# A change to a kernel

A Trainium2 kernel in raw Bass. Each change is traced through the code before it is run; then its result is given, and at the end why.

## The inputs

The reference program's inputs, by name, type and shape:

~~~text
x: float32 [64, 64, 128]
ctx_1024: float32 [64, 64, 128]
mask_Bx1xSxS2_ik1: int32 [64, 1, 64, 64]
L0_xattn_Wq: float32 [128, 1024]
L0_xattn_bq: float32 [1024]
L0_xattn_Wk: float32 [128, 1024]
L0_xattn_bk: float32 [1024]
L0_xattn_Wv: float32 [128, 1024]
L0_xattn_bv: float32 [1024]
L0_xattn_Wu: float32 [1024, 128]
L0_xattn_bu: float32 [128]
L0_ffn_Wq: float32 [16, 8, 128]
L0_ffn_bq: float32 [16, 8]
L0_ffn_Wk: float32 [16, 8, 128]
L0_ffn_bk: float32 [16, 8]
L0_ffn_Wv: float32 [16, 8, 128]
L0_ffn_bv: float32 [16, 8]
L0_ffn_We: float32 [8, 128, 128]
L0_ffn_be: float32 [8, 128]
L0_ffn_Wsw: float32 [8, 128]
L0_ffn_bsw: float32 [8]
L0_ffn_gamma: float32 [128]
L0_ffn_beta: float32 [128]
L1_xattn_Wv: float32 [128, 128]
L1_xattn_bv: float32 [128]
L1_xattn_Wk: float32 [128, 128]
L1_xattn_bk: float32 [128]
L1_xattn_Wq: float32 [128, 128]
L1_xattn_bq: float32 [128]
L1_xattn_Wo: float32 [128, 128]
L1_xattn_bo: float32 [128]
L1_ffn_W_gate: float32 [128, 8]
L1_ffn_W_in: float32 [8, 128, 512]
L1_ffn_b_in: float32 [8, 512]
L1_ffn_W_out: float32 [8, 512, 128]
L1_ffn_b_out: float32 [8, 128]
~~~

## The kernel

This version passes the check below. Parts that the changes do not touch are left out, as marked.

~~~python
from contextlib import ExitStack
import concourse.bass as bass
from concourse import mybir
F32 = mybir.dt.float32
BF16 = mybir.dt.bfloat16
I32 = mybir.dt.int32
U32 = mybir.dt.uint32
ALU = mybir.AluOpType
ACT = mybir.ActivationFunctionType
AX = mybir.AxisListType
P = 128
BATCHES, SEQ, D = 64, 64, 128
TILES = BATCHES * SEQ // P
# ... lines 14 to 30 left out
class Tile:
# ... lines 32 to 35 left out
    def back(self, lag):
        at = self.at - lag
        groups = at // self.size
        return Tile(self.group + groups if groups else self.group, at % self.size, self.count, self.size)
# ... lines 40 to 47 left out
def over_tiles(eng, step, lag, count=TILES, size=2):
    first = (lag + 2 * size - 1) // size
    for s in range(first * size):
        step(Tile(s // size, s % size, count, size))
    with eng.Fori(first, count // size) as group:
        for at in range(size):
            step(Tile(group, at, count, size))
    for s in range(count, count + lag):
        step(Tile(s // size, s % size, count, size))
# ... lines 57 to 76 left out
def wide_attention(nc, dram, keep):
    ctx = ExitStack()
    with ctx:
# ... lines 80 to 111 left out
        up_ps = m.ps("up", [P, 512])
# ... lines 113 to 150 left out
        def _(sp):
# ... lines 152 to 169 left out
            def step(t):
                u = t.back(-2)
# ... lines 172 to 178 left out
        def _(pe):
# ... lines 180 to 213 left out
            def project_v(t, half):
                pe.wait_ge(q_done if half == 0 else k_done, t.index * 2 + 2)
                last = pe.matmul(proj_ps[half][:, :, :], xc_t[:, t.odd, 1, :], wv[:, half * 512:half * 512 + 512],
                                 start=True, stop=True)
                last.then_inc(v_filled, 1)
# ... lines 219 to 245 left out
            def up(t):
                pe.wait_ge(out_t_done, t.index + 1)
                wait(pe, x_done, t.index)
                for n in range(PAIRS * 2):
                    last = pe.matmul(up_ps[:, 0:D], out_t[:, t.odd, n // 2, n % 2, :, :], wu[:, n // 2, n % 2, :],
                                     start=(n == 0), stop=(n == PAIRS * 2 - 1))
                last.then_inc(up_done, 1)
            pe.wait_ge(bu_ready, 1)
            def step(t):
                now, one, two, three = t, t.back(1), t.back(2), t.back(3)
# ... lines 256 to 264 left out
                if one.live:
                    project_q(one, 1)
                    project_k(one, 1)
                    project_v(one, 0)
                if three.live:
                    up(three)
                if one.live:
                    project_v(one, 1)
                if now.live:
                    turn_in(now)
            over_tiles(pe, step, 3)
        @block.scalar
        def _(act):
# ... lines 278 to 292 left out
            def bring_v(t, half):
                act.wait_ge(v_filled, 2 * t.index + half + 1)
                if half == 0:
                    wait(act, mixed, t.index - 1)
                for b in range(PER_TILE):
                    for p in range(2):
                        frm = proj_ps[half][b * SEQ:(b + 1) * SEQ, :, :].rearrange(
                            "k (c p) (h d) -> k c p h d", p=2, h=2)[:, :, p, :, :]
                        last = act.copy(
                            v_block[p * SEQ:(p + 1) * SEQ, t.odd, b, 2 * half:2 * half + 2, :, p, :], frm)
                last.then_inc(v_done, 1)
# ... lines 304 to 313 left out
            def bring_in(t):
                act.wait_ge(turned_in, t.index + 1)
                wait(act, v_filled, 2 * t.index - 2)
                act.copy(xc_t[:, t.odd, :, :], norm_ps[:, 0:2 * P]).then_inc(xc_done, 1)
            def step(t):
                now, one, two, three = t, t.back(1), t.back(2), t.back(3)
# ... lines 320 to 327 left out
                if one.live:
                    bring_k(one, 1)
                    bring_v(one, 0)
                    bring_v(one, 1)
                if now.live:
                    bring_in(now)
            over_tiles(act, step, 3)
        @block.vector
        def _(dve):
# ... lines 337 to 354 left out
            def normalize(t):
                dve.wait_ge(rstd_done, t.index + 1)
                wait(dve, turned_in, t.index - 1)
                dve.tensor_scalar(xn[:, t.odd, :], x[:, t.index, :], mean_var[:, t.odd, 0:1],
                                  rstd[:, t.odd:t.odd + 1], ALU.subtract, ALU.mult).then_inc(xn_done, 1)
# ... lines 360 to 387 left out
            def step(t):
                now, one, two, three = t, t.back(1), t.back(2), t.back(3)
# ... lines 390 to 397 left out
                if now.live:
                    normalize(now)
# ... lines 400 to 404 left out
            over_tiles(dve, step, 3)
        @block.gpsimd
        def _(pool):
            pool.wait_ge(keep["ident_ready"], keep["ident_count"])
            pool.wait_ge(bu_ready, 1)
            def step(t):
                now, two = t, t.back(2)
# ... lines 412 to 423 left out
            over_tiles(pool, step, 2)
def routed_attention(nc, dram, keep):
    ctx = ExitStack()
    with ctx:
# ... lines 428 to 540 left out
        def _(pe):
# ... lines 542 to 612 left out
            def project_v(t):
                pe.wait_ge(qk_done, t.index + 1)
                pe.matmul(qkv_ps[:, 2, :], e_t[:, t.odd, :], w_t[:, 2, :], start=True, stop=True).then_inc(v_filled, 1)
            def step(t):
                now, one, two, three, four = t, t.back(1), t.back(2), t.back(3), t.back(4)
# ... lines 618 to 623 left out
                if four.live:
                    turn_hidden(four)
                if three.live:
                    turn_prob(three)
                if one.live:
                    project_v(one)
                if four.live:
                    experts(four, 0)
                if three.live:
                    mix(three)
                if four.live:
                    experts(four, 1)
                    count(four)
            over_tiles(pe, step, 4)
        @block.scalar
        def _(act):
# ... lines 640 to 670 left out
            def bring_in(t):
                act.wait_ge(e_turned, t.index + 1)
                wait(act, v_filled, t.index - 1)
                act.copy(e_t[:, t.odd, :], small_ps[:, 0:P]).then_inc(e_t_done, 1)
                act.copy(e_all[:, t.index, :], e_now[:, t.odd, :]).then_inc(e_kept, 1)
# ... lines 676 to 680 left out
            def bring_v(t):
                act.wait_ge(v_filled, t.index + 1)
                wait(act, mixed, t.index - 1)
                for b in range(PER_TILE):
                    for p in range(2):
                        frm = qkv_ps[b * SEQ:(b + 1) * SEQ, 2, :].rearrange("k (c p m) -> k c p m", p=2, m=2 * HD)[:, :, p, :]
                        last = act.copy(v_block[p * SEQ:(p + 1) * SEQ, t.odd, b, :, p, 0:2 * HD], frm)
                last.then_inc(v_done, 1)
            def step(t):
                now, one, three, four, five = t, t.back(1), t.back(3), t.back(4), t.back(5)
# ... lines 691 to 694 left out
                if five.live:
                    weigh(five)
                if four.live:
                    bring_hidden(four)
                if now.live:
                    bring_in(now)
                if three.live:
                    bring_prob(three)
                if four.live:
                    route_exp(four)
                if one.live:
                    bring_v(one)
            over_tiles(act, step, 5)
        @block.vector
        def _(dve):
# ... lines 710 to 735 left out
            def normalize(t):
                dve.wait_ge(rstd_done, t.index + 1)
                wait(dve, e_turned, t.index - 1)
                wait(dve, e_kept, t.index - 1)
                dve.tensor_scalar(e_now[:, t.odd, :], x[:, t.index, :], mean_var[:, t.odd, 0:1],
                                  rstd[:, t.odd:t.odd + 1], ALU.subtract, ALU.mult).then_inc(e_done, 1)
# ... lines 742 to 819 left out
            def step(t):
                now, two, four, five, six = t, t.back(2), t.back(4), t.back(5), t.back(6)
                if five.live:
                    admit(five)
                if now.live:
                    moments(now)
                if four.live:
                    take_hidden(four)
                if six.live:
                    finish_scale(six)
                if now.live:
                    normalize(now)
                if two.live:
                    mask(two)
                if four.live:
                    route(four)
                if five.live:
                    finish(five)
            over_tiles(dve, step, 6)
        @block.gpsimd
        def _(pool):
# ... lines 841 to 895 left out
            def step(t):
                now, one, two, four, five, six = t, t.back(1), t.back(2), t.back(4), t.back(5), t.back(6)
                if now.live:
                    scale_root(now)
                if four.live:
                    bias_hidden(four)
                if six.live:
                    finish(six)
                if one.live:
                    spread_q(one)
                if five.live:
                    bias_x(five)
                if two.live:
                    shift(two)
                if five.live:
                    scale_z_root(five)
            over_tiles(pool, step, 6)
def masked_attention(nc, dram, keep):
    ctx = ExitStack()
    with ctx:
# ... lines 916 to 961 left out
        prob_turned, prob_t_done, mixed = m.sem("prob_turned"), m.sem("prob_t_done"), m.sem("mixed")
        share_done, out_raw_done, out_done = m.sem("share_done"), m.sem("out_raw_done"), m.sem("out_done")
        out_turned, out_t_done, up_done, x_done = m.sem("out_turned"), m.sem("out_t_done"), m.sem("up_done"), m.sem("x_done")
        ctx_tiles = dram["ctx_1024"].rearrange("b s d -> (b s) d").rearrange("(t p) d -> t p d", p=P)
        block = ctx.enter_context(nc.Block())
        LOADS = 8
        @block.sync
        def _(sp):
            for n, name in enumerate(("Wq", "Wk", "Wv", "Wo")):
                sp.dma_start(w_in[:, n, :], dram[f"L1_xattn_{name}"]).then_inc(loaded, DMA)
            for to, name in ((bq, "bq"), (bk, "bk")):
                sp.dma_start(to[:, :], dram[f"L1_xattn_{name}"].rearrange("(e o) -> e o", o=1)).then_inc(loaded, DMA)
            for to, name in ((bv, "bv"), (bo, "bo")):
                sp.dma_start(to[:, :], dram[f"L1_xattn_{name}"].partition_broadcast(P)).then_inc(loaded, DMA)
            sp.dma_start(ctx_in[:, 0, :], ctx_tiles[0]).then_inc(ctx_loaded[0], DMA)
            sp.dma_start(ctx_in[:, 1, :], ctx_tiles[1]).then_inc(ctx_loaded[1], DMA)
            def step(t):
                u = t.back(-2)
                sp.wait_ge(turned_in, t.index + 1)
                sp.dma_start(ctx_in[:, u.odd, :], ctx_tiles[u.index]).then_inc(ctx_loaded[u.odd], DMA)
            with sp.Fori(0, TILES // 2 - 1) as group:
                step(Tile(group, 0))
                step(Tile(group, 1))
        @block.tensor
        def _(pe):
            pe.wait_ge(loaded, LOADS * DMA)
            for n in range(4):
                last = pe.transpose(turn_in_ps[:, n, :], w_in[:, n, :], ident[:, :])
            last.then_inc(w_turned, 1)
            pe.wait_ge(w_done, 1)
            pe.wait_ge(zeroed, 3)
            def scores(t):
                for b in range(PER_TILE):
                    pe.wait_ge(q_block_done[b], t.index + 1)
                wait(pe, masked, 2 * t.index)
                for b in range(PER_TILE):
                    for c in range(CHUNKS):
                        last = pe.matmul(score_ps[:, b, c * SEQ:(c + 1) * SEQ], q_block[:, t.odd, b, 2 * c:2 * c + 2, :],
                                         qk[:, t.odd, 1, b * SEQ:(b + 1) * SEQ], start=True, stop=True)
                last.then_inc(scored, 1)
            def turn_prob(t):
                pe.wait_ge(exp_done, t.index + 1)
                wait(pe, prob_t_done, t.index)
                for b in range(PER_TILE):
                    for c in range(PAIRS):
                        h = b * CHUNKS + 2 * c
                        last = pe.transpose(turn_ps[:, b, c * P:(c + 1) * P], expo[:, t.odd, h:h + 2, :], ident[:, :])
                last.then_inc(prob_turned, 1)
            def mix(t):
                pe.wait_ge(prob_t_done, t.index + 1)
                pe.wait_ge(v_done, t.index + 1)
                wait(pe, out_raw_done, t.index)
                for b in range(PER_TILE):
                    for c in range(PAIRS):
                        at = (b * PAIRS + c) * 2 * VCOL
                        last = pe.matmul(mix_ps[:, at:at + 2 * VCOL], prob_t[:, t.odd, b, c, :],
                                         v_block[:, t.odd, b, c, :, :], start=True, stop=True)
                last.then_inc(mixed, 1)
            def turn_out(t):
                pe.wait_ge(out_done, t.index + 1)
                wait(pe, x_done, t.index)
                pe.transpose(turn_in_ps[:, 2, :], out[:, t.odd, :], ident[:, :]).then_inc(out_turned, 1)
            def up(t):
                pe.wait_ge(out_t_done, t.index + 1)
                at = t.index + 6
                pe.wait_ge(xc_done, min(at, TILES) if isinstance(at, int) else at)
                pe.matmul(turn_in_ps[:, 3, :], out_t[:, t.odd, :], w_t[:, 3, :], start=True, stop=True).then_inc(up_done, 1)
            def turn_in(t):
                pe.wait_ge(xn_done, t.index + 1)
                pe.wait_ge(ctx_loaded[t.odd], (t.group + 1) * DMA)
                wait(pe, xc_done, t.index)
                wait(pe, x_done, t.index - 5)
                pe.transpose(turn_in_ps[:, 0, :], xn[:, t.odd, :], ident[:, :])
                pe.transpose(turn_in_ps[:, 1, :], ctx_in[:, t.odd, :], ident[:, :]).then_inc(turned_in, 1)
            def project_qk(t):
                pe.wait_ge(xc_done, t.index + 1)
                wait(pe, qk_done, t.index)
                pe.matmul(qk_ps[:, 0, :], w_t[:, 0, :], xc_t[:, t.odd, 0, :], start=True, stop=True)
                pe.matmul(qk_ps[:, 1, :], w_t[:, 1, :], xc_t[:, t.odd, 1, :], start=True, stop=True).then_inc(qk_filled, 1)
            def project_v(t):
# ... lines 1042 to 1050 stand in the diff
                    scores(two)
                if now.live:
                    turn_in(now)
                if five.live:
# ... lines 1055 to 1065 stand in the diff
            act.copy(w_t[:, :, :], turn_in_ps[:, :, :]).then_inc(w_done, 1)
            act.wait_ge(loaded, LOADS * DMA)
            act.wait_ge(zeroed, 3)
            def bring_out(t):
                act.wait_ge(out_turned, t.index + 1)
                wait(act, up_done, t.index - 1)
                act.copy(out_t[:, t.odd, :], turn_in_ps[:, 2, :]).then_inc(out_t_done, 1)
            def bring_prob(t):
                act.wait_ge(prob_turned, t.index + 1)
                wait(act, mixed, t.index - 1)
                act.copy(prob_t[:, t.odd, :, :, :], turn_ps[:, :, :]).then_inc(prob_t_done, 1)
            def exponent(t):
                act.wait_ge(shifted, t.index + 1)
                act.activation(expo[:, t.odd, :, :], expo[:, t.odd, :, :], ACT.Exp, scale=D ** -0.5).then_inc(exp_done, 1)
            def bring_in(t):
                act.wait_ge(turned_in, t.index + 1)
                wait(act, v_filled, t.index - 1)
                act.copy(xc_t[:, t.odd, :, :], turn_in_ps[:, 0:2, :]).then_inc(xc_done, 1)
            def bring_qk(t):
                act.wait_ge(qk_filled, t.index + 1)
                wait(act, scored, t.index - 1)
                for b in range(PER_TILE):
                    wait(act, q_block_done[b], t.index - 1)
                act.activation(qk[:, t.odd, 0, :], qk_ps[:, 0, :], ACT.Identity, bias=bq[:, :])
                act.activation(qk[:, t.odd, 1, :], qk_ps[:, 1, :], ACT.Identity, bias=bk[:, :]).then_inc(qk_done, 1)
            def bring_v(t):
                act.wait_ge(v_filled, t.index + 1)
                wait(act, mixed, t.index - 1)
                for b in range(PER_TILE):
                    for p in range(2):
                        frm = v_ps[b * SEQ:(b + 1) * SEQ, 0:D].rearrange("k (c p m) -> k c p m", p=2, m=2 * HD)[:, :, p, :]
                        last = act.copy(v_block[p * SEQ:(p + 1) * SEQ, t.odd, b, :, p, 0:2 * HD], frm)
                last.then_inc(v_done, 1)
            def step(t):
# ... lines 1100 to 1115 stand in the diff
            dve.memset(v_block[:, :, :, :, :, :], 0.0).then_inc(zeroed, 1)
            dve.wait_ge(zeroed, 1)
            for p in range(2):
                dve.memset(v_block[p * SEQ:(p + 1) * SEQ, :, :, :, p, 2 * HD:VCOL], 1.0).then_inc(zeroed, 1)
            dve.wait_ge(loaded, LOADS * DMA)
            dve.wait_ge(masks_done, 1)
            dve.wait_ge(keep["mask_loaded"], 2 * DMA)
            def moments(t):
                dve.bn_stats(stats[:, t.odd, :], x[:, t.index, :]).then_inc(stats_done, 1)
                dve.wait_ge(stats_done, t.index + 1)
                wait(dve, xn_done, t.index - 1)
                apart(dve)
                dve.bn_aggr(mean_var[:, t.odd, :], stats[:, t.odd, :]).then_inc(mean_done, 1)
                dve.wait_ge(mean_done, t.index + 1)
                wait(dve, rstd_done, t.index - 1)
                dve.tensor_scalar(var_eps[:, t.odd:t.odd + 1], mean_var[:, t.odd, 1:2], EPS, None,
                                  ALU.add).then_inc(var_done, 1)
            def normalize(t):
                dve.wait_ge(rstd_done, t.index + 1)
                wait(dve, turned_in, t.index - 1)
                dve.tensor_scalar(xn[:, t.odd, :], x[:, t.index, :], mean_var[:, t.odd, 0:1],
                                  rstd[:, t.odd:t.odd + 1], ALU.subtract, ALU.mult).then_inc(xn_done, 1)
            def mask(t):
                dve.wait_ge(scored, t.index + 1)
                dve.wait_ge(valid_done, t.index + 1)
                wait(dve, shifted, t.index - 1)
                for b in range(PER_TILE):
                    dve.scalar_tensor_tensor(
                        score[:, t.odd, b * CHUNKS:(b + 1) * CHUNKS, :],
                        score_ps[:, b, :].rearrange("p (c k) -> p c k", k=SEQ), 1e-20,
                        many(valid[:, t.odd, b, :], CHUNKS, 1), ALU.subtract, ALU.mult).then_inc(masked, 1)
                dve.wait_ge(masked, 2 * t.index + 2)
                dve.tensor_reduce(top[:, t.odd, :], score[:, t.odd, :, :], AX.X, ALU.max).then_inc(top_done, 1)
            def take_out(t):
                dve.wait_ge(mixed, t.index + 1)
                sums = mix_ps[:, 0:PER_TILE * PAIRS * 2 * VCOL].rearrange("p (b n m) -> p b n m", b=PER_TILE, m=VCOL)
                dve.reciprocal(share[:, t.odd, :, :], sums[:, :, :, 2 * HD:VCOL].rearrange("p b n o -> p b (n o)")).then_inc(share_done, 1)
                dve.wait_ge(share_done, t.index + 1)
                wait(dve, out_done, t.index - 1)
                for b in range(PER_TILE):
                    for h in range(2):
                        rows = slice(h * SEQ, (h + 1) * SEQ)
                        to = out_raw[b * SEQ:(b + 1) * SEQ, t.odd, :].rearrange("q (n h d) -> q n h d", h=2, d=HD)[:, :, h, :]
                        last = dve.tensor_tensor(to, sums[rows, b, :, h * HD:(h + 1) * HD],
                                                 many(share[rows, t.odd, b, :], HD), ALU.mult)
                last.then_inc(out_raw_done, 1)
            def residual(t):
                dve.wait_ge(up_done, t.index + 1)
                dve.wait_ge(x_biased, t.index + 1)
                dve.tensor_tensor(x[:, t.index, :], turn_in_ps[:, 3, :], x[:, t.index, :], ALU.add).then_inc(x_done, 1)
            def spread_q(t):
                dve.wait_ge(qk_done, t.index + 1)
                wait(dve, scored, t.index - 1)
                dve.tensor_tensor(q_block[:, t.odd, 1, :, :], many(qk[:, t.odd, 0, SEQ:P], HEADS, 1),
                                  many(head_of[:, :], SEQ), ALU.mult).then_inc(q_block_done[1], 1)
            def find_valid(t):
                wait(dve, masked, 2 * t.index - 2)
                dve.tensor_scalar(valid[:, t.odd, :, :].rearrange("p b k -> p (b k)"),
                                  keep["mask"][:, t.index, :], 0, None, ALU.not_equal).then_inc(valid_done, 1)
            def step(t):
                now, one, two, four, six = t, t.back(1), t.back(2), t.back(4), t.back(6)
                if now.live:
                    moments(now)
# ... lines 1179 to 1188 stand in the diff
                    mask(two)
            over_tiles(dve, step, 6)
        @block.gpsimd
        def _(pool):
            pool.memset(head_of[:, :], 1.0).then_inc(masks_filled, 1)
            pool.wait_ge(masks_filled, 1)
            pool.affine_select(out=head_of[:, :], in_=head_of[:, :], compare_op=ALU.is_ge, fill=0.0, base=0,
                               pattern=[[-HD, HEADS]], channel_multiplier=1).then_inc(masks_filled, 1)
            pool.wait_ge(masks_filled, 2)
            pool.affine_select(out=head_of[:, :], in_=head_of[:, :], compare_op=ALU.is_ge, fill=0.0, base=HD - 1,
                               pattern=[[HD, HEADS]], channel_multiplier=-1).then_inc(masks_done, 1)
            pool.wait_ge(masks_done, 1)
            pool.wait_ge(loaded, LOADS * DMA)
            def shift(t):
                pool.wait_ge(top_done, t.index + 1)
                wait(pool, prob_turned, t.index - 1)
                pool.tensor_tensor(expo[:, t.odd, :, :], score[:, t.odd, :, :], many(top[:, t.odd, :], SEQ),
                                   ALU.subtract).then_inc(shifted, 1)
            def spread_q(t):
                pool.wait_ge(qk_done, t.index + 1)
                wait(pool, scored, t.index - 1)
                pool.tensor_tensor(q_block[:, t.odd, 0, :, :], many(qk[:, t.odd, 0, 0:SEQ], HEADS, 1),
                                   many(head_of[:, :], SEQ), ALU.mult).then_inc(q_block_done[0], 1)
            def scale_root(t):
                pool.wait_ge(var_done, t.index + 1)
                pool.tensor_tensor(rstd[:, t.odd:t.odd + 1], var_eps[:, t.odd:t.odd + 1], eps_pow[:, :],
                                   ALU.pow).then_inc(rstd_done, 1)
            def bias_x(t):
                pool.wait_ge(xn_done, t.index + 1)
                pool.tensor_tensor(x[:, t.index, :], x[:, t.index, :], bo[:, :], ALU.add).then_inc(x_biased, 1)
            def bias_out(t):
                pool.wait_ge(out_raw_done, t.index + 1)
                wait(pool, out_turned, t.index - 1)
                pool.tensor_tensor(out[:, t.odd, :], out_raw[:, t.odd, :], bv[:, :], ALU.add).then_inc(out_done, 1)
            def step(t):
                now, one, three, four = t, t.back(1), t.back(3), t.back(4)
                if three.live:
                    shift(three)
                if now.live:
                    scale_root(now)
                if one.live:
                    spread_q(one)
                if now.live:
                    bias_x(now)
                if four.live:
                    bias_out(four)
            over_tiles(pool, step, 4)
def load_mlp(nc, dram, keep):
    with ExitStack() as ctx:
        m = Memory(nc, ctx, "load")
        rows = EXPERTS * BLOCKS + EXPERTS
        bias = m.sb("bias", [rows, P])
        rest = m.sb("rest", [rows, 2, P])
        part = m.sb("part", [rows, 3, P], BF16)
        loaded, split = m.sem("loaded"), m.sem("split")
        block = ctx.enter_context(nc.Block())
        @block.sync
        def _(sp):
            sp.dma_start(bias[0:EXPERTS * BLOCKS, :], dram["L1_ffn_b_in"].rearrange("x (c m) -> (x c) m", m=P)).then_inc(loaded, DMA)
            sp.dma_start(bias[EXPERTS * BLOCKS:rows, :], dram["L1_ffn_b_out"]).then_inc(loaded, DMA)
            sp.wait_ge(split, 6)
            for n in range(3):
                sp.dma_start(keep["b_parts"][32 * n:32 * n + 1, :], part[:, n, :]).then_inc(keep["b_loaded"], DMA)
            sp.wait_ge(keep["b_loaded"], 3 * DMA)
        @block.vector
        def _(dve):
            dve.memset(keep["b_parts"][:, :].bitcast(U32), 0).then_inc(split, 1)
            dve.wait_ge(loaded, 2 * DMA)
            dve.tensor_copy(part[:, 0, :], bias[:, :]).then_inc(split, 1)
            dve.wait_ge(split, 2)
            dve.tensor_tensor(rest[:, 0, :], bias[:, :], part[:, 0, :], ALU.subtract).then_inc(split, 1)
            dve.wait_ge(split, 3)
            dve.tensor_copy(part[:, 1, :], rest[:, 0, :]).then_inc(split, 1)
            dve.wait_ge(split, 4)
            dve.tensor_tensor(rest[:, 1, :], rest[:, 0, :], part[:, 1, :], ALU.subtract).then_inc(split, 1)
            dve.wait_ge(split, 5)
            dve.tensor_copy(part[:, 2, :], rest[:, 1, :]).then_inc(split, 1)
        @block.scalar
        def _(act):
            for n in range(EXPERTS):
# ... lines 1269 to 1271 left out
def select_experts(nc, dram, keep):
    ctx = ExitStack()
    with ctx:
# ... lines 1275 to 1297 left out
        both = m.sb("both", [P, 2, 1])
# ... lines 1299 to 1343 left out
        def _(pe):
# ... lines 1345 to 1360 left out
            def step(t):
                one, two = t.back(1), t.back(2)
# ... lines 1363 to 1368 left out
            over_tiles(pe, step, 2)
# ... lines 1370 to 1373 left out
        def _(act):
            def step(t):
                one, two = t.back(1), t.back(2)
# ... lines 1377 to 1389 left out
            over_tiles(act, step, 2)
        @block.vector
        def _(dve):
# ... lines 1393 to 1406 left out
            def normalize(t):
                dve.wait_ge(rstd_done, t.index + 1)
                wait(dve, turned, t.index - 1)
                wait(dve, xn_copied, t.index - 1)
                dve.tensor_scalar(xn[:, t.odd, :], x[:, t.index, :], mean_var[:, t.odd, 0:1],
                                  rstd[:, t.odd:t.odd + 1], ALU.subtract, ALU.mult).then_inc(xn_done, 1)
# ... lines 1413 to 1456 left out
            def step(t):
                one, two = t.back(1), t.back(2)
# ... lines 1459 to 1462 left out
                if t.live:
                    normalize(t)
                if two.live:
                    address(two)
            over_tiles(dve, step, 2)
# ... lines 1468 to 1509 left out
        def _(pool):
# ... lines 1511 to 1532 left out
            def step(t):
                two = t.back(2)
# ... lines 1535 to 1540 left out
            over_tiles(pool, step, 2)
# ... lines 1542 to 1549 left out
def run_experts(nc, dram, keep):
    ctx = ExitStack()
    with ctx:
# ... lines 1553 to 1573 left out
        def _(sp):
# ... lines 1575 to 1582 left out
            def step(t):
                eight = t.back(8)
# ... lines 1585 to 1588 left out
            over_tiles(sp, step, 8, SORTED, BUFS)
# ... lines 1590 to 1592 left out
        def _(pe):
# ... lines 1594 to 1620 left out
            def step(t):
                one, two, three = t.back(1), t.back(2), t.back(3)
# ... lines 1623 to 1630 left out
            over_tiles(pe, step, 3, SORTED, BUFS)
        @block.scalar
        def _(act):
            def step(t):
                one = t.back(1)
# ... lines 1636 to 1643 left out
            over_tiles(act, step, 1, SORTED, BUFS)
        @block.vector
        def _(dve):
            dve.memset(ones[:, :], 1.0).then_inc(ready, 1)
            def step(t):
                two, three = t.back(2), t.back(3)
# ... lines 1650 to 1657 left out
            over_tiles(dve, step, 3, SORTED, BUFS)
# ... lines 1659 to 1768 left out
~~~

## The check

Each version is built for the chip and then run in the instruction-level simulator with its race detector on. The run must end, and the outputs must be finite and agree with the reference within bounds. A version can fail by a data race, a semaphore race, a deadlock, NaN or inf, wrong values, a read of memory that it has not written, or a refusal by the build. The simulator fills memory that was never written with NaN and refuses most reads of bytes that still belong to an earlier tile. The race detector takes semaphore waits and drains, with what follows from them, as order. Queue order serves between TensorE's matmuls and transposes, except in the row-tile case below; on another engine it does not order a compute instruction's write after an earlier compute instruction's read, whatever the distance. It also counts as data races, when nothing orders them, two engines on one PSUM bank and 32-partition quadrant, reads included; two matmuls from different row tiles of one tiling mode into one bank and quadrant; and two Pool instructions in which different Q7 cores both read or both write the same 16 partitions, the cores being counted from each operand's start partition. A wait on an engine's compute instruction covers its earlier compute instructions. Most reads of SBUF or PSUM bytes last written under another tensor's name are refused, padding included.

## Change 1, to the kernel above

~~~diff
--- before.py
+++ after.py
@@ -1042,9 +1042,13 @@
                 wait(pe, v_done, t.index)
                 pe.matmul(v_ps[:, 0:D], xc_t[:, t.odd, 1, :], w_t[:, 2, :], start=True, stop=True).then_inc(v_filled, 1)
             def step(t):
-                now, one, two, three, four, five = t, t.back(1), t.back(2), t.back(3), t.back(4), t.back(5)
+                now, one, two, three, four, five, six = t, t.back(1), t.back(2), t.back(3), t.back(4), t.back(5), t.back(6)
                 if one.live:
                     project_qk(one)
+                if six.live:
+                    up(six)
+                if two.live:
+                    project_v(two)
                 if four.live:
                     mix(four)
                 if two.live:
@@ -1055,11 +1059,7 @@
                     turn_out(five)
                 if three.live:
                     turn_prob(three)
-                if two.live:
-                    project_v(two)
-                if five.live:
-                    up(five)
-            over_tiles(pe, step, 5)
+            over_tiles(pe, step, 6)
         @block.scalar
         def _(act):
             act.wait_ge(w_turned, 1)
@@ -1100,16 +1100,16 @@
                 now, one, two, three, five = t, t.back(1), t.back(2), t.back(3), t.back(5)
                 if one.live:
                     bring_qk(one)
+                if two.live:
+                    bring_v(two)
                 if three.live:
                     exponent(three)
+                if now.live:
+                    bring_in(now)
                 if five.live:
                     bring_out(five)
-                if now.live:
-                    bring_in(now)
                 if three.live:
                     bring_prob(three)
-                if two.live:
-                    bring_v(two)
             over_tiles(act, step, 5)
         @block.vector
         def _(dve):
@@ -1179,10 +1179,10 @@
                 if one.live:
                     find_valid(one)
                     spread_q(one)
+                if now.live:
+                    normalize(now)
                 if four.live:
                     take_out(four)
-                if now.live:
-                    normalize(now)
                 if six.live:
                     residual(six)
                 if two.live:
~~~

### Trace

1. Hunks, in order.
 - PE `step`: adds `six`; `up` moves from tile s-5 at the end to tile s-6 in second place; `project_v(two)` moves to third. Touches `turn_in_ps` slot 3, `v_ps`, `up_done`, `v_filled`.
 - PE tail: the old calls go, and the lag becomes 6.
 - ACT `step`: `bring_v(two)` moves to second; `bring_in(now)` now precedes `bring_out(five)`. Touches `turn_in_ps` slots 0, 1, 2, `xc_t`, `out_t`, `v_block`.
 - DVE `step`: `normalize(now)` moves before `take_out(four)`. Touches `xn`, `mix_ps`.

2. Loop bounds for PE. With lag 6 and size 2, `first` = (6+3)//2 = 4, so steps 0 to 7 are static, `Fori(4, 16)` covers 8 to 31, and the tail is 32 to 37. `up` runs for tile 0 at s=6 and tile 31 at s=37. Its wait is `min(at, TILES)`: 6 at s=6, 32 at s=37. In the loop the largest tile is 25, with value 31. No count exceeds the 32 increments of `xc_done`.

3. Can the moved `up(s-6)` stall PE for ever? It waits for `out_t_done` >= s-5, given by `bring_out(s-6)` at ACT step s-1, and for `xc_done` >= s, given by `bring_in(s-1)`, also at ACT step s-1. Both rest on PE step s-1 (`turn_in(s-1)`, `turn_out(s-6)`). At s=6 that is `bring_out(0)` and `bring_in(5)`. Both are reachable.

4. Can `project_v(s-2)` or `bring_v(s-2)` form a cycle? `project_v` waits `v_done` >= s-2, from `bring_v(s-3)` one step earlier. `bring_v(s-2)` waits `mixed` >= s-3, from `mix(s-4)`. PE reaches that after `project_v`; it needs `prob_t_done` and `v_done` >= s-3 and `out_raw_done` >= s-4, all from earlier steps. At s=10: `mix(6)` needs values 7, 7, 6. No cycle. The read of `xc_t` by `project_v(s-2)` follows `project_qk(s-2)`, which waited `xc_done`. `bring_in(s)` overwrites that slot only after `v_filled` >= s-1, which is this `project_v`.

5. DVE. `normalize(s)` needs `rstd_done` >= s+1. Pool gives it after `shift(s-3)`, which needs `top_done` >= s-2 from `mask(s-3)` at DVE step s-1. `turned_in` >= s-1 is past. `take_out(s-4)` needs `mix(s-4)`, which PE issues before `turn_in(s)`. `turn_in(s)` waits `x_done` >= s-5, i.e. `residual(s-6)`, which waits `up(s-6)`, already issued. The chain ends.

6. The bank next. `turn_in_ps` has four slots of 128 columns; as fp32 that is 4*128*4 = 2048 bytes, one bank (its declaration is left out). The PSUM page of the Trainium skill says that two engines meeting in one bank and quadrant collide even on disjoint columns. So each PE write needs an order against each ACT or DVE read of any slot.

7. `up(s-6)` against earlier readers: its own waits cover `bring_in(s-1)` and `bring_out(s-6)`. `turn_out(s-6)` at step s-1 waited `x_done` >= s-6, covering `residual(s-7)`. At s=37, `turn_out(31)` had waited 31, covering `residual(30)`. Then `turn_in(s)` waits `x_done` >= s-5, so `residual(s-6)` has finished reading. These pairs are ordered.

8. `turn_out(s-5)` against `bring_in(s)`: PE issues `turn_in(now)` and next `turn_out(five)`. The latter writes slot 2 after only `pe.wait_ge(out_done, t.index + 1)` and `wait(pe, x_done, t.index)`. Before the change ACT did `bring_out(five)`, with `act.wait_ge(out_turned, t.index + 1)`, ahead of `bring_in(now)`, so the read of slots 0 and 1 followed the transpose into slot 2. Now `bring_in(now)` waits `turned_in` >= s+1 and `v_filled` >= s-1, neither of which covers `turn_out(s-5)`.

9. Does anything indirect hold `turn_out` back? At s=5 it is `turn_out(0)`: `out_done` >= 1 comes from Pool `bias_out(0)` at step 4, and the `x_done` count is 0. `bring_in(5)` raises `xc_done` to 6, and PE first waits for that at step 7. At s=10, `turn_out(5)` needs `out_done` >= 6 from `bias_out(5)` at Pool step 9 and `x_done` >= 5 from `residual(4)`. `residual(4)` depends on `up(4)`, not on `bring_in(10)`. Hence ACT reads slots 0 and 1 while PE may write slot 2, on all four quadrants, with no path either way.

10. From s=32 on, `bring_in` is dead, so the pair is limited to steps 5 to 31. `bring_out(s-5)` itself still waits `out_turned`, and the next `up` waits `out_t_done`; that side stays ordered.

11. Weighing: no cycle, no overrun count and no stale operand was found. The unordered PE write and ACT read of one bank from step 5 on exists on every schedule, since no wait links them. The forecast is a data race by PSUM bank conflict between `turn_out(five)` and `bring_in(now)`.

Verdict before the run: it fails with a data race (chance of passing: 4 in 100).

### Result

The version failed with a data race.

~~~text
PsumBankConflict: PSUM bank conflict (core 0): Activation READ(mask_turn_in_ps) and the earlier PE WRITE(mask_turn_in_ps) both use PSUM bank 0, partitions 0-31, and nothing orders them: the earlier instruction is PE instruction #3731 and engine Activation is only synchronized with PE instructions through #3730.
Prior Instruction I-4105 :  PE Matmult wait:S[mask_out_done]>=1 out=[dt.float32@mask_turn_in_ps_set+256:[[512, 128], [1, 128]]] in=[dt.float32@net_ident_set:[[128, 128], [1, 128]], dt.float32@mask_out_set:[[256, 128], [1, 128]]] start_tensor_calc=True stop_tensor_calc=True is_transpose=True tile_size=(128, 128) tile_position=(0, 0)  update:S[mask_out_turned]++1
Current Instruction I-4631 : ACT TensorCopy wait:S[mask_v_filled]>=4 out=[dt.float32@mask_xc_t_set+256:[[512, 128], [1, 256]]] in=[dt.float32@mask_turn_in_ps_set:[[512, 128], [1, 256]]]  update:S[mask_xc_done]++1
~~~

## Trying a fix

Steps 8 and 9 found it. PE #3731, waiting `mask_out_done` >= 1, is `turn_out(0)`; the ACT read waiting `mask_v_filled` >= 4 is `bring_in(5)`, synchronized only through #3730. `turn_out` must wait for `bring_in` of five tiles later, which keeps the new ACT order.

~~~diff
--- before.py
+++ after.py
@@ -1021,4 +1021,6 @@
                 pe.wait_ge(out_done, t.index + 1)
                 wait(pe, x_done, t.index)
+                at = t.index + 6
+                pe.wait_ge(xc_done, min(at, TILES) if isinstance(at, int) else at)
                 pe.transpose(turn_in_ps[:, 2, :], out[:, t.odd, :], ident[:, :]).then_inc(out_turned, 1)
             def up(t):
~~~

`turn_out(s-5)` now waits `xc_done` >= s+1, so `bring_in(s)` has finished. That read needs `turn_in(s)` and `project_v(s-2)`, both issued earlier, so no cycle appears. The loop ends at tile 26 with count 32, and the tail is capped. The later `bring_out(s-5)` read is covered by `up(s-5)` before `turn_in(s+1)`. The main risk left is another conflict hidden behind the first, in left-out PSUM placement. Chance of passing: 90 in 100.

The patched version passed the check.

The run confirms the cure in the simulator; the patched version was not run on a chip. All three reorderings stay. The patch gives up freedom for `turn_out(five)`, and the `turn_prob(three)` queued behind it, to issue before `bring_in(now)` has finished. The `xc_done` wait in `up` asks for a count that `turn_out` of the same tile has already waited for, so it looks redundant; no run tested its removal.

## Why change 1 failed

The deciding rule is that two engines on one bank and quadrant conflict even at disjoint columns. It stands in the check and in the Trainium skill's PSUM page. Before the change, the `out_turned` wait in `bring_out(five)`, ahead of `bring_in(now)` on ACT, gave the order. The page reports measured hardware errors and wrong read data for overlapping accesses, so a run on a chip could go wrong too.

The trace in hindsight. The forecast was right. Step 8 decided it, and step 9 tested it at s=5, the reported trip. Step 9 has one false clause: after `bring_in(5)` raises `xc_done` to 6, "PE first waits for that at step 7". The first such waits are at step 6, in `up(0)` and `project_qk(5)`, both for 6. Either comes after `turn_out(0)` in PE order, so the finding stands. Step 6 took the fp32 bank layout from a left-out declaration; the message confirms fp32 and the 512-element row. The patched version keeps the PE, ACT and DVE reorderings, so its pass supports, for the simulator, steps 3, 4, 5 and 7.

To carry over. When calls on an engine are reordered and their tiles share a PSUM bank, check whether the call moved later held the only wait on another engine's write to that bank, even where the columns are disjoint.
